# A change to a kernel

A Trainium2 kernel in Tile for eight cores. Each change is traced through the code before it is run; then its result is given, and at the end why.

## The inputs

From the reference program:

~~~python
kernel_name = 'mk_sandwich_d1_jaxref_r8_e312d3'
~~~

The reference program's inputs, by name, type and shape, before any split over the cores:

~~~text
L0_attn_x: bfloat16 [16, 256, 128]
L0_attn_W_qkv: bfloat16 [128, 384]
L0_attn_b_qkv: bfloat16 [384]
L0_attn_W_out: bfloat16 [128, 128]
L0_attn_b_out: bfloat16 [128]
L0_ffn_Wfc_s: bfloat16 [128, 512]
L0_ffn_bfc_s: bfloat16 [512]
L0_ffn_Wproj_s: bfloat16 [512, 128]
L0_ffn_bproj_s: bfloat16 [128]
L0_ffn_Wr: bfloat16 [128, 8]
L0_ffn_Wfc: bfloat16 [8, 128, 512]
L0_ffn_bfc: bfloat16 [8, 512]
L0_ffn_Wproj: bfloat16 [8, 512, 128]
L0_ffn_bproj: bfloat16 [8, 128]
~~~

## The kernel

This version passes the check below.

~~~python
import math
import concourse.bass as bass
import concourse.tile as tile
from concourse import mybir
from concourse.ap import dram_disjoint_views
from concourse.kernels.custom_comms.operand import get_peer_info
from concourse.libnrt import PhysicalAddress, logical_to_physical_core_id
F32 = mybir.dt.float32
F16 = mybir.dt.float16
BF16 = mybir.dt.bfloat16
U32 = mybir.dt.uint32
ALU = mybir.AluOpType
ACT = mybir.ActivationFunctionType
P = 128
D = 128
NB = 2
NT = 4
H = 16
NE = 8
C = 4
HID = C * P
SCALE = 8 ** -0.5
CH = 64
EPS_HI = 134 * 2.0 ** -27
def input_shard_spec():
    return {"L0_attn_x": (("core_a", "core_b", "hbm"), None, None)}
def kernel(tc, ins, outs):
    nc = tc.nc
    out = outs[0]
    x = ins["L0_attn_x"]
    with (
        tc.sbuf_pool(name="const", bufs=1) as cp,
        tc.sbuf_pool(name="wts", bufs=1) as wp,
        tc.sbuf_pool(name="act", bufs=1) as ap,
        tc.sbuf_pool(name="work", bufs=3) as wk,
        tc.psum_pool(name="ph", bufs=2) as ph,
        tc.psum_pool(name="pa", bufs=2) as pa,
        tc.psum_pool(name="py", bufs=2) as py,
    ):
        nc.scalar.preload_act_table_set("natural_log_exp_and_others")
        x_sb = ap.tile([P, NB, 2, D], BF16, name="x_sb")
        xr = x[:, :, :].rearrange("b (p j) d -> b p j d", j=2)
        wqkv = wp.tile([P, 3 * D], BF16, name="wqkv")
        brow = wp.tile([P, 3 * D], BF16, name="brow")
        borow = wp.tile([P, D], BF16, name="borow")
        nc.sync.dma_start(out=x_sb[:, 0, :, :], in_=xr[0])
        for s, eng in enumerate((nc.scalar, nc.sync)):
            eng.dma_start(out=x_sb[64 * s:64 * s + 64, 1, :, :], in_=x[1].rearrange("(i q s) d -> s q i d", i=2, s=2)[s])
        nc.scalar.dma_start(out=wqkv[:], in_=ins["L0_attn_W_qkv"][:, :])
        def zero(t, eng=None):
            (eng or nc.vector).memset(t.bitcast(F32), 0.0)
        zero(brow[:])
        nc.sync.dma_start(out=brow[0:1, :], in_=ins["L0_attn_b_qkv"][None, :])
        onesr = cp.tile([P, P], F16, name="onesr")
        zero(onesr[:])
        nc.vector.memset(onesr[0:1, :], 1.0)
        nc.vector.memset(onesr[64:65, :], 1.0)
        epsd = cp.tile([P, H * 2], BF16, name="epsd")
        zero(epsd[:], nc.gpsimd)
        nc.gpsimd.memset(epsd[0:1, :], EPS_HI)
        nc.gpsimd.memset(epsd[64:65, :], 1e-6 - EPS_HI)
        ident = cp.tile([P, P], F16, name="ident")
        zero(ident[:])
        hblk = cp.tile([P, H], F32, name="hblk")
        nc.vector.memset(hblk[:], 1.0)
        mask01 = cp.tile([P, NB, CH], F16, name="mask01")
        negm = cp.tile([P, NB, CH], BF16, name="negm")
        zero(negm[:])
        zero(borow[:], nc.gpsimd)
        zrow = cp.tile([1, HID], BF16, name="zrow")
        zero(zrow[:], nc.gpsimd)
        wout = wp.tile([P, D], BF16, name="wout")
        nc.sync.dma_start(out=wout[:], in_=ins["L0_attn_W_out"][:, :])
        nc.sync.dma_start(out=borow[0:1, :], in_=ins["L0_attn_b_out"][None, :])
        wrr = wp.tile([P, 2, NE], BF16, name="wrr")
        nc.sync.dma_start(out=wrr[:, 0, :], in_=ins["L0_ffn_Wr"][:, :])
        nc.sync.dma_start(out=wrr[:, 1, :], in_=ins["L0_ffn_Wr"][P - 1:P, :].broadcast_to([P, NE]))
        wraw = wp.tile([P, 9, HID], BF16, name="wraw")
        wlast = wp.tile([P, 9, HID], BF16, name="wlast")
        wfc = [wp.tile([P, HID], F16, name=f"wfc{e}") for e in range(9)]
        wpj = wp.tile([P, 9, C, D], BF16, name="wpj")
        bpj = wp.tile([P, D], BF16, name="bpj")
        zero(bpj[:], nc.gpsimd)
        L = P - 1
        nc.sync.dma_start(out=wlast[L:P, :, :], in_=zrow[:].unsqueeze(1).broadcast_to([1, 9, HID]))
        nc.sync.dma_start(out=wraw[L:P, 1:9, :], in_=ins["L0_ffn_bfc"][None, :, :])
        nc.sync.dma_start(out=wraw[L:P, 0, :], in_=ins["L0_ffn_bfc_s"][None, :])
        for lo, hi in ((0, 2), (2, 5), (5, 8)):
            n = hi - lo
            nc.sync.dma_start(out=wraw[0:L, lo + 1:hi + 1, :], in_=ins["L0_ffn_Wfc"][lo:hi, 0:L, :].rearrange("e k h -> k e h"))
            nc.sync.dma_start(out=wlast[0:L, lo + 1:hi + 1, :],
                              in_=ins["L0_ffn_Wfc"][lo:hi, L:P, :].rearrange("e k h -> k e h").broadcast_to([L, n, HID]))
            nc.sync.dma_start(out=wpj[:, lo + 1:hi + 1, :, :],
                              in_=ins["L0_ffn_Wproj"][lo:hi, :, :].rearrange("e (p c) d -> p e c d", c=C))
        nc.sync.dma_start(out=wraw[0:L, 0, :], in_=ins["L0_ffn_Wfc_s"][0:L, :])
        nc.sync.dma_start(out=wlast[0:L, 0, :], in_=ins["L0_ffn_Wfc_s"][L:P, :].broadcast_to([L, HID]))
        nc.sync.dma_start(out=wpj[:, 0, :, :], in_=ins["L0_ffn_Wproj_s"][:, :].rearrange("(p c) d -> p c d", c=C))
        nc.sync.dma_start(out=bpj[1:9, :], in_=ins["L0_ffn_bproj"][:, :])
        nc.sync.dma_start(out=bpj[0:1, :], in_=ins["L0_ffn_bproj_s"][None, :])
        nc.gpsimd.affine_select(out=ident[:], in_=ident[:], compare_op=ALU.not_equal, fill=1.0, base=0,
                                pattern=[[-1, P]], channel_multiplier=1)
        epsc = cp.tile([P, 1], F32, name="epsc")
        nc.gpsimd.memset(epsc[:], 1e-5)
        lnc = cp.tile([P, 1], F32, name="lnc")
        nc.gpsimd.memset(lnc[:], math.log(2.0 / D))
        for c in range(2):
            sl = slice(c * CH, (c + 1) * CH)
            nc.gpsimd.affine_select(out=negm[sl, 0, :], in_=negm[sl, 0, :], compare_op=ALU.is_ge, fill=-1.0e30, base=0,
                                    pattern=[[1, CH]], channel_multiplier=-1)
        nc.gpsimd.affine_select(out=hblk[:], in_=hblk[:], compare_op=ALU.is_ge, fill=0.0, base=0,
                                pattern=[[-8, H]], channel_multiplier=1)
        nc.gpsimd.affine_select(out=hblk[:], in_=hblk[:], compare_op=ALU.is_ge, fill=0.0, base=7,
                                pattern=[[8, H]], channel_multiplier=-1)
        hsel = cp.tile([P, 4], F32, name="hsel")
        identb = cp.tile([P, P], BF16, name="identb")
        vflat = [ap.tile([P, 2 * H * 2 * 9], F16, name=f"vblk{b}") for b in range(NB)]
        vblk = [v[:].rearrange("p (i h c e) -> p i h c e", i=2, h=H, c=2) for v in vflat]
        for b in range(NB):
            zero(vflat[b][:])
            for c in range(2):
                nc.gpsimd.memset(vblk[b][c * CH:(c + 1) * CH, :, :, c, 8:9], 1.0)
        iota8 = cp.tile([P, NE], F32, name="iota8")
        nc.gpsimd.iota(iota8[:], pattern=[[1, NE]], base=0, channel_multiplier=0,
                       allow_small_or_imprecise_dtypes=True)
        pm = cp.tile([P, 2, 2], F32, name="pm")
        nc.vector.memset(pm[:, 0, :], 0.5)
        nc.vector.memset(pm[:, 1, :], -0.5)
        neghalf = cp.tile([P, NT], F32, name="neghalf")
        nc.gpsimd.memset(neghalf[:], -0.5)
        gate = [ap.tile([P, 2, 9], F32, name=f"gate{b}") for b in range(NB)]
        gh = [ap.tile([P, 2, P], F16, name=f"gh{b}") for b in range(NB)]
        for b in range(NB):
            nc.gpsimd.memset(gate[b][:], 1.0)
            zero(gh[b][:], nc.gpsimd)
        wqs = cp.tile([P, D], F16, name="wqs")
        bqs = cp.tile([P, D], F16, name="bqs")
        nc.gpsimd.tensor_scalar(out=bqs[:], in0=brow[:, 0:D], scalar1=SCALE, scalar2=0.0, op0=ALU.mult, op1=ALU.add)
        nc.gpsimd.tensor_scalar(out=wqs[:], in0=wqkv[:, 0:D], scalar1=SCALE, scalar2=0.0, op0=ALU.mult, op1=ALU.add)
        for c in range(4):
            mv = negm[32 * c:32 * c + 32, 1, :].rearrange("p (s q) -> p s q", s=2)
            nc.gpsimd.affine_select(out=mv, in_=mv, compare_op=ALU.is_ge, fill=-1.0e30, base=-(c % 2),
                                    pattern=[[1, 2], [2, CH // 2]], channel_multiplier=-2)
        def rsqrt_pool(dst, var):
            ve = wk.tile([P, 2], F32, name="ve")
            n = var.shape[1]
            nc.vector.tensor_scalar(out=ve[:, 0:n], in0=var, scalar1=1e-5, scalar2=None, op0=ALU.add)
            nc.gpsimd.tensor_tensor(out=dst, in0=ve[:, 0:n], in1=neghalf[:, 0:n], op=ALU.pow)
        def rsqrt_act(dst, var):
            n = var.shape[1]
            lnv = wk.tile([P, 2], F32, name="lnv")
            nc.scalar.activation(lnv[:, 0:n], var, ACT.Ln, bias=epsc[:])
            nc.scalar.activation(dst, lnv[:, 0:n], ACT.Exp, scale=-0.5)
        x1 = [[ap.tile([P, D], F32, name=f"x1_{b}{i}") for i in range(2)] for b in range(NB)]
        xf = [[ap.tile([P, D], F16, name=f"xf{b}{i}") for i in range(2)] for b in range(NB)]
        for b in range(NB):
            for i in range(2):
                nc.gpsimd.memset(xf[b][i][:, D - 1:D], 1.0)
        xfT = [ap.tile([P, 2 * P], F16, name=f"xfT{b}") for b in range(NB)]
        acc = [[ap.tile([P, D], F32, name=f"acc{b}{i}") for i in range(2)] for b in range(NB)]
        accB = [ap.tile([P, D], F32, name=f"accB{i}") for i in range(2)]
        accBh = [ap.tile([P, D], F16, name=f"accBh{i}") for i in range(2)]
        out0 = ap.tile([P, 2, D], BF16, name="out0")
        out1 = [ap.tile([P, D], BF16, name=f"out1{i}") for i in range(2)]
        wr = wp.tile([P, NE], F16, name="wr")
        S = [dict() for _ in range(NB)]
        def gather(cc, sem, dst, src):
            for arm in tc.SwitchCoreId([mybir.EngineType.Pool]):
                rank = arm.logical % 8
                first = arm.logical - rank
                at = [PhysicalAddress.from_phys(logical_to_physical_core_id(first + r, arm.node_id_4), node_id=arm.node_id_4)
                      for r in range(8)]
                to = get_peer_info(at[rank], at[0])
                for s in range(2):
                    cc.remote_dma(dst[:, rank, s * D:(s + 1) * D], src[64 * s:64 * s + 64, :], remote_sem=sem, pid=to.peer_pid,
                                  routing_id=to.peer_routing_id, dma_engine_mask=to.peer_dma_mask)
                if rank == 0:
                    cc.wait_entry_barrier(synchronizes=[dst[:]])
                    arrivals = sum(bin(get_peer_info(at[r], at[0]).peer_dma_mask).count("1") for r in range(8))
                    cc.wait_inc(sem, 2 * arrivals, acquire=[dst[:]])
        hgs = {}
        ones2 = onesr[:].unsqueeze(1).broadcast_to([P, 2, P])
        def warm(n, pool, tag):
            w = pool.tile([P, 4, P], F32, name=tag)
            for _ in range(n):
                nc.tensor.matmul(w[:], lhsT=onesr[:], rhs=onesr[:].unsqueeze(1).broadcast_to([P, 4, P]), start=True, stop=True)
        def warm_s(b, n):
            for _ in range(n):
                nc.tensor.matmul(S[b]["ko"][:, 288:512], lhsT=onesr[:], rhs=ones2[:, :, 0:112], start=False, stop=True, skip_group_check=True)
        def warm_o(b, n):
            for _ in range(n):
                nc.tensor.matmul(S[b]["ko"][:, 0:256], lhsT=onesr[:], rhs=ones2, start=True, stop=True, skip_group_check=True)
        def ln1_bn(b, i):
            if i == 0:
                S[b]["mv"] = wk.tile([P, 2, 2], F32, name="mv")
                S[b]["rs"] = wk.tile([P, 2], F32, name="rs")
                S[b]["st1"] = [wk.tile([P, 6], F32, name="st", bufs=8) for _ in range(2)]
            nc.vector.bn_stats(out=S[b]["st1"][i][:], in_=x_sb[:, b, i, :])
        def ln1_fin(b):
            for i in range(2):
                nc.vector.bn_aggr(out=S[b]["mv"][:, i, :], in_=S[b]["st1"][i][:])
            rsqrt_act(S[b]["rs"][:], S[b]["mv"][:, :, 1])
        def ln1_apply(b):
            mv, rs = S[b]["mv"], S[b]["rs"]
            xn = wk.tile([P, 2, D], F16, name="xn", bufs=2)
            if b == 0:
                S[1]["tp2"] = S[0]["tp2"] = pa.tile([P, NB, 2, P], F16, name="a")
            tp = S[b]["tp2"][:, b, :, :]
            for i in range(2):
                nc.vector.tensor_scalar(out=xn[:, i, :], in0=x_sb[:, b, i, :], scalar1=mv[:, i, 0:1], scalar2=rs[:, i:i + 1],
                                        op0=ALU.subtract, op1=ALU.mult)
                nc.tensor.transpose(tp[:, i, :], xn[:, i, :], ident[:])
            S[b]["tp"] = tp
        def xnt(b, copy):
            xnT = wk.tile([P, 256], F16, name="xnT", bufs=2)
            if b == 0:
                copy(xnT[:].rearrange("k (p j) -> k j p", j=2), S[b]["tp"])
            else:
                copy(xnT[:].rearrange("k (j c s q) -> k j s c q", j=2, c=2, s=2),
                     S[b]["tp"].rearrange("k j (s c q) -> k j s c q", c=2, s=2))
            S[b]["xnT"] = xnT
        def q_bias(b, q_ps, k_ps, one_bank):
            nc.tensor.matmul(k_ps, lhsT=brow[:, D:2 * D], rhs=ones2, start=True, stop=False, skip_group_check=True)
            nc.tensor.matmul(q_ps, lhsT=bqs[:], rhs=ones2, start=not one_bank, stop=False, skip_group_check=True)
            S[b]["qk"] = [q_ps, k_ps]
        def v_bias(b, v_ps):
            nc.tensor.matmul(v_ps[:], lhsT=onesr[:], rhs=brow[:, 2 * D:3 * D].unsqueeze(1).broadcast_to([P, 2, D]),
                             start=True, stop=False, skip_group_check=True)
            S[b]["v"] = v_ps
        def qk(b):
            xnT, qk_ps = S[b]["xnT"], S[b]["qk"]
            nc.tensor.matmul(qk_ps[0], lhsT=wqs[:], rhs=xnT[:], start=False, stop=True, skip_group_check=True)
            nc.tensor.matmul(qk_ps[1], lhsT=wqkv[:, D:2 * D], rhs=xnT[:], start=False, stop=True, skip_group_check=True)
        def expj(b, j):
            ee = wk.tile([P, 256], F16, name="eej", bufs=2)
            nc.scalar.activation(ee[:], S[b]["qk"][j], ACT.Exp)
            S[b].setdefault("ee", {})[j] = ee[:]
        def expf(b, both):
            ee = wk.tile([P, 2, 256], F16, name="ee", bufs=1)
            nc.scalar.activation(ee[:], both, ACT.Exp)
            S[b]["ee"] = [ee[:, j, :] for j in range(2)]
            S[b]["eef"] = ee[:]
        def vmm(b):
            xnT, v_ps = S[b]["xnT"], S[b]["v"]
            for i in range(2):
                nc.tensor.matmul(v_ps[:, i, :], lhsT=xnT[:, i * P:(i + 1) * P], rhs=wqkv[:, 2 * D:3 * D],
                                 start=False, stop=True, skip_group_check=True)
        def vev(b, c, copy):
            sl = slice(c * CH, (c + 1) * CH)
            copy(vblk[b][sl, :, :, c, 0:8], S[b]["v"][sl, :, :].rearrange("p i (h e) -> p i h e", h=H))
        def ee_min(ee):
            nc.vector.tensor_scalar(out=ee, in0=ee, scalar1=1.0, scalar2=1e-4, op0=ALU.min, op1=ALU.add)
        def feat(b, j):
            nm = "qk"[j] + "T"
            dst = ap.tile([P, 256], F16, name=f"{nm}{b}")
            S[b][nm] = dst
            nc.vector.scalar_tensor_tensor(out=dst[:], in0=S[b]["qk"][j], scalar=1.0001, in1=S[b]["ee"][j],
                                           op0=ALU.add, op1=ALU.max)
        def qx_new(b):
            S[b]["qx"] = ap.tile([P, 4, 256], F16, name=f"qx{b}")
        def qxa(b, j):
            nc.scalar.activation(S[b]["qx"][:, j, :], S[b]["qT"][:], ACT.Copy, scale=hsel[:, j:j + 1])
        def qxv(b, j, eng=None):
            (eng or nc.vector).tensor_scalar(out=S[b]["qx"][:, j, :], in0=S[b]["qT"][:], scalar1=hsel[:, j:j + 1], scalar2=None, op0=ALU.mult)
        def kt(b, pool, tag):
            ko = pool.tile([P, 512], F32, name=tag)
            S[b]["ko"] = ko
            S[b]["o"] = ko[:, 0:288].rearrange("p (h c e) -> p h c e", h=H, c=2)
            ktp = ko[:, 384:512].bitcast(F16).rearrange("p (i n) -> p i n", i=2)
            for i in range(2):
                nc.tensor.transpose(ktp[:, i, :], S[b]["kT"][:, i * P:(i + 1) * P], ident[:])
            S[b]["ktp"] = ktp
        def ktev(b):
            ktok = ap.tile([P, 2, P], F16, name=f"ktok{b}")
            nc.vector.tensor_copy(ktok[:], S[b]["ktp"])
            S[b]["ktok"] = ktok
        def sc_new(b):
            s0 = ph.tile([P, 2, 2, 4, CH], F32, name="h")
            s1 = ph.tile([P, 2, 2, 4, CH], F32, name="h")
            at = [s0[:, 0, :, :, :], s0[:, 1, :, :, :], s1[:, 0, :, :, :], s1[:, 1, :, :, :]]
            S[b]["s"] = {r: at[n] for n, r in enumerate(((0, 1, 2, 3), (1, 2, 3, 0))[b])}
            S[b]["PT"] = [wk.tile([P, 2, 4, CH], F16, name=f"PT{r}", bufs=2) for r in range(4)]
        def sc_mask(b, rs=(2, 3, 1)):
            for r in rs:
                nc.tensor.matmul(S[b]["s"][r], lhsT=identb[:], rhs=negm[:, b, :].unsqueeze(1).broadcast_to([P, 8, CH]), start=True, stop=False, skip_group_check=True)
        def sc(b):
            kT, qx, sps = S[b]["kT"], S[b]["qx"], S[b]["s"]
            for i in range(2):
                for c in range(2):
                    for r in range(4):
                        t0 = i * P + c * CH
                        nc.tensor.matmul(sps[r][c * CH:(c + 1) * CH, i, :, :],
                                         lhsT=kT[32 * r:32 * r + 32, t0:t0 + CH],
                                         rhs=qx[32 * r:32 * r + 32, :, t0:t0 + CH],
                                         start=(r == 0 and i == 0), stop=(i == 1), skip_group_check=True)
        def relu_r(b, r):
            nc.scalar.activation(S[b]["PT"][r][:], S[b]["s"][r], ACT.Relu)
        def relu_i(b, r, i):
            nc.scalar.activation(S[b]["PT"][r][:, i, :, :], S[b]["s"][r][:, i, :, :], ACT.Relu)
        def maskv(b):
            nc.vector.tensor_tensor(out=S[b]["PT"][0][:], in0=S[b]["s"][0],
                                    in1=mask01[:, b, :].unsqueeze(1).unsqueeze(1).broadcast_to([P, 2, 4, CH]), op=ALU.mult)
        def states(b):
            ktok = S[b]["ktok"]
            st_ps = py.tile([P, 3, H, 9], F32, name="y")
            plan = [(0, 0, 0), (1, 0, 0), (2, 0, 0), (2, 1, 0), (1, 0, 1), (2, 0, 1)]
            for n, (g, i, c) in enumerate(plan):
                sl = slice(0, CH) if c == 0 else slice(0, P)
                nc.tensor.matmul(st_ps[:, g, :, :], lhsT=ktok[sl, i, :], rhs=vblk[b][sl, i, :, c, :],
                                 start=(n == 0), stop=(n == len(plan) - 1), skip_group_check=True)
            S[b]["st"] = st_ps
        def stm(b):
            t = wk.tile([P, 3, H, 9], F16, name="stm")
            nc.vector.tensor_tensor(out=t[:], in0=S[b]["st"][:],
                                    in1=hblk[:].unsqueeze(1).unsqueeze(3).broadcast_to([P, 3, H, 9]), op=ALU.mult)
            S[b]["stm"] = t
        def ao(b, groups):
            PT, o_ps = S[b]["PT"], S[b]["o"]
            for r in groups:
                for h in range(4):
                    for i in range(2):
                        nc.tensor.matmul(o_ps[i * CH:(i + 1) * CH, 4 * r + h, :, :], lhsT=PT[r][:, i, h, :],
                                         rhs=vblk[b][:, i, 4 * r + h, :, :], start=False, stop=False, skip_group_check=True)
        def ao_eps(b):
            nc.tensor.matmul(S[b]["o"][:, :, :, 8], lhsT=onesr[:], rhs=epsd[:].rearrange("p (h c) -> p h c", c=2), start=True,
                             stop=False, skip_group_check=True)
        def ao_states(b):
            qT, st, o_ps = S[b]["qT"], S[b]["stm"], S[b]["o"]
            for i in range(2):
                for c in range(2):
                    g = 2 * i + c
                    if g == 0:
                        continue
                    nc.tensor.matmul(o_ps[i * CH:(i + 1) * CH, :, c, :], lhsT=qT[:, g * CH:(g + 1) * CH], rhs=st[:, g - 1, :, :],
                                     start=False, stop=(c == 1), skip_group_check=True)
        def nrm1(b):
            S[b]["rec"] = wk.tile([P, H, 2], F32, name="rec")
            nc.vector.reciprocal(out=S[b]["rec"][:], in_=S[b]["o"][:, :, :, 8])
        def nrm2(b):
            o_sb = wk.tile([P, 2, H, 8], F16, name="o_sb")
            nc.vector.tensor_tensor(out=o_sb[:].rearrange("p c h e -> p h c e"), in0=S[b]["o"][:, :, :, 0:8],
                                    in1=S[b]["rec"][:].unsqueeze(3).broadcast_to([P, H, 2, 8]), op=ALU.mult)
            S[b]["osb"] = o_sb
        def tpo(b):
            o_sb = S[b]["osb"]
            tp = S[b]["ktp"]
            for c in range(2):
                nc.tensor.transpose(tp[:, c, :], o_sb[:, c, :, :].rearrange("p h e -> p (h e)"), ident[:])
            S[b]["tpo"] = tp
        def yp_bias(b):
            y_ps = pa.tile([P, 2, D], F32, name="a")
            nc.tensor.matmul(y_ps[:], lhsT=onesr[:], rhs=borow[:].unsqueeze(1).broadcast_to([P, 2, D]), start=True, stop=False,
                             skip_group_check=True)
            S[b]["yp"] = y_ps
        def ot(b, copy):
            oT = wk.tile([P, 2 * P], F16, name="oT")
            if b == 0:
                copy(oT[:].rearrange("p (i c q) -> p c i q", i=2, c=2), S[b]["tpo"].rearrange("p c (i q) -> p c i q", i=2))
            else:
                copy(oT[:].rearrange("p (i c q) -> p c i q", i=4, c=2), S[b]["tpo"].rearrange("p c (i q) -> p c i q", i=4))
            S[b]["oT"] = oT
        def wo(b):
            oT, y_ps = S[b]["oT"], S[b]["yp"]
            oTj = oT[:].rearrange("p (n j) -> p j n" if b == 0 else "p (j n) -> p j n", j=2)
            for i in range(2):
                nc.tensor.matmul(y_ps[:, i, :], lhsT=oTj[:, i, :], rhs=wout[:], start=False, stop=True, skip_group_check=True)
        def pair(b, m, r):
            mv = wk.tile([P, 2, 2], F32, name="mvp", bufs=4)
            rs = wk.tile([P, 2], F32, name="rsp", bufs=4)
            S[b][m] = [mv[:, i, :] for i in range(2)]
            S[b][m + "t"] = mv
            S[b][r] = [rs[:, i:i + 1] for i in range(2)]
            S[b][r + "t"] = rs
            return mv, rs
        lnp = {}
        def ln_bn(b, m, i, src):
            if i == 0:
                lnp[b, m] = [wk.tile([P, 6], F32, name="st", bufs=8) for _ in range(2)]
            nc.vector.bn_stats(out=lnp[b, m][i][:], in_=src)
        def ln_fin(b, m, r, rsqrt):
            mv, rs = pair(b, m, r)
            for i in range(2):
                nc.vector.bn_aggr(out=mv[:, i, :], in_=lnp[b, m][i][:])
            rsqrt(rs[:], mv[:, :, 1])
        def ln_joint(b, src, m, r, rsqrt=rsqrt_pool):
            for i in range(2):
                ln_bn(b, m, i, src(i))
            ln_fin(b, m, r, rsqrt)
        def vx_eps(b):
            S[b]["vxe"] = ap.tile([P, 2], F32, name=f"vxe{b}")
            nc.vector.tensor_scalar(out=S[b]["vxe"][:], in0=S[b]["mv"][:, :, 1], scalar1=1e-5, scalar2=None, op0=ALU.add)
        def cov(b, i):
            if i == 0:
                S[b]["cov"] = wk.tile([P, 2], F32, name="cov")
            junk = wk.tile([P, D], F32, name="prod", bufs=2)
            nc.vector.scalar_tensor_tensor(out=junk[:], in0=x_sb[:, b, i, :], scalar=S[b]["mv"][:, i, 0:1],
                                           in1=S[b]["yp"][:, i, :], op0=ALU.subtract, op1=ALU.mult,
                                           accum_out=S[b]["cov"][:, i:i + 1])
        def rsqrt_act2(dst, var):
            lnv = wk.tile([P, 2], F32, name="lnv")
            nc.scalar.activation(lnv[:], var, ACT.Ln, bias=epsc[:])
            nc.scalar.activation(dst, lnv[:], ACT.Exp, scale=-0.5)
            S[0]["rs2"] = wk.tile([P, 2], F32, name="rs2", bufs=1)
            nc.scalar.activation(S[0]["rs2"][:], lnv[:], ACT.Exp, scale=-0.5, bias=lnc[:])
        def vy_half(b):
            S[b]["vy"] = wk.tile([P, 2], F32, name="vy")
            nc.vector.tensor_scalar(out=S[b]["vy"][:], in0=S[b]["mvbt"][:, :, 1], scalar1=D / 2.0, scalar2=None, op0=ALU.mult)
        def tt(eng, name, in0, in1, op):
            t = wk.tile([P, 2], F32, name=name)
            eng.tensor_tensor(out=t[:], in0=in0, in1=in1, op=op)
            return t[:]
        def x1_w2(b):
            S[b]["w"] = wk.tile([P, 2], F32, name="xw")
            for i in range(2):
                nc.vector.scalar_tensor_tensor(out=S[b]["w"][:, i:i + 1], in0=S[b]["vy"][:, i:i + 1], scalar=S[b]["rb"][i],
                                               in1=S[b]["cov"][:, i:i + 1], op0=ALU.mult, op1=ALU.add)
        def cov2(b):
            S[b]["c2"] = wk.tile([P, 2], F32, name="c2")
            nc.vector.tensor_scalar(out=S[b]["c2"][:], in0=S[b]["cov"][:], scalar1=2.0 / D, scalar2=None, op0=ALU.mult)
        def x1_rs_act(b):
            S[b]["rc"], lnv = [], [wk.tile([P, 1], F32, name="lnv1") for _ in range(2)]
            for i in range(2):
                nc.scalar.activation(lnv[i][:], S[b]["w"][:, i:i + 1], ACT.Ln, bias=S[b]["vxe"][:, i:i + 1],
                                     scale=S[b]["rs2"][:, i:i + 1])
            for i in range(2):
                rc = wk.tile([P, 1], F32, name="rc1", bufs=4)
                nc.scalar.activation(rc[:], lnv[i][:], ACT.Exp, scale=-0.5)
                S[b]["rc"].append(rc[:])
        def x1_rs_pool(b):
            g, rs = nc.gpsimd, S[b]["rbt"][:]
            w = tt(g, "pw", tt(g, "pt", S[b]["mvbt"][:, :, 1], rs, ALU.mult), S[b]["c2"][:], ALU.add)
            ve = tt(g, "pv", tt(g, "pu", w, rs, ALU.mult), S[b]["vxe"][:], ALU.add)
            rc = wk.tile([P, 2], F32, name="rc2", bufs=1)
            g.tensor_tensor(out=rc[:], in0=ve, in1=neghalf[:, 0:2], op=ALU.pow)
            S[b]["rc"] = [rc[:, i:i + 1] for i in range(2)]
        def x1_cm(b):
            S[b]["cm"] = wk.tile([P, 2], F32, name="cm", bufs=2)
            nc.vector.tensor_tensor(out=S[b]["cm"][:], in0=S[b]["mvbt"][:, :, 0], in1=S[b]["rbt"][:], op=ALU.mult)
        def x1_mc(b):
            mc = tt(nc.vector, "mc", S[b]["cm"][:], S[b]["mv"][:, :, 0], ALU.add)
            S[b]["mc"] = [mc[:, i:i + 1] for i in range(2)]
        def x1_add(b, i):
            nc.vector.scalar_tensor_tensor(out=x1[b][i][:], in0=S[b]["yp"][:, i, :], scalar=S[b]["rb"][i],
                                           in1=x_sb[:, b, i, :], op0=ALU.mult, op1=ALU.add)
        def xf_apply(b, i):
            nc.vector.tensor_scalar(out=xf[b][i][:, 0:D - 1], in0=x1[b][i][:, 0:D - 1], scalar1=S[b]["mc"][i],
                                    scalar2=S[b]["rc"][i], op0=ALU.subtract, op1=ALU.mult)
        def xf_tr(b, i):
            if i == 0:
                S[b]["tpx"] = pa.tile([P, 2 * P], F16, name="a")
            nc.tensor.transpose(S[b]["tpx"][:, i * P:(i + 1) * P], xf[b][i][:], ident[:])
        def xf_ev(b, copy):
            copy(xfT[b][:], S[b]["tpx"][:])
        def xf_ev1(b, i, copy):
            copy(xfT[b][:, i * P:(i + 1) * P], S[b]["tpx"][i])
        def x1_fix(b):
            for i in range(2):
                nc.gpsimd.tensor_scalar(out=x1[b][i][:], in0=x1[b][i][:], scalar1=S[b]["cm"][:, i:i + 1], scalar2=0.0,
                                        op0=ALU.subtract, op1=ALU.add)
        def logits(b):
            lg = pa.tile([P, 2, NE], F32, name="a")
            for i in range(2):
                nc.tensor.matmul(lg[:, i, :], lhsT=xfT[b][:, i * P:(i + 1) * P], rhs=wr[:], start=True, stop=True)
            S[b]["lg"] = lg
        def route_max(b):
            S[b]["mx"] = wk.tile([P, 2, NE], F32, name="mx")
            for i in range(2):
                nc.vector.max(out=S[b]["mx"][:, i, :], in_=S[b]["lg"][:, i, :])
        def route_ix(b):
            S[b]["ix"] = wk.tile([P, 2, NE], U32, name="ix")
            for i in range(2):
                nc.vector.max_index(out=S[b]["ix"][:, i, :], in_max=S[b]["mx"][:, i, :], in_values=S[b]["lg"][:, i, :])
        def route_dd(b):
            S[b]["dd"] = wk.tile([P, 2], F32, name="dd")
            mx = S[b]["mx"]
            nc.vector.tensor_tensor(out=S[b]["dd"][:], in0=mx[:, :, 0], in1=mx[:, :, 1], op=ALU.subtract)
        def route_ixf(b):
            S[b]["ixf"] = wk.tile([P, 2, 2], F32, name="ixf")
            nc.vector.tensor_copy(S[b]["ixf"][:], S[b]["ix"][:, :, 0:2])
        def route1(b):
            route_max(b)
            route_ix(b)
            route_dd(b)
            route_ixf(b)
        def tanh(b):
            th = wk.tile([P, 2], F32, name="th")
            nc.scalar.activation(th[:], S[b]["dd"][:], ACT.Tanh, scale=0.5)
            S[b]["th"] = th
        def route2(b):
            ixf, th = S[b]["ixf"], S[b]["th"]
            oh = wk.tile([P, 2, 2, NE], F32, name="oh")
            nc.vector.tensor_tensor(out=oh[:], in0=iota8[:].unsqueeze(1).unsqueeze(1).broadcast_to([P, 2, 2, NE]),
                                    in1=ixf[:].rearrange("p i k -> p k i").unsqueeze(3).broadcast_to([P, 2, 2, NE]),
                                    op=ALU.is_equal)
            ab = wk.tile([P, 2, 2], F32, name="ab")
            nc.gpsimd.tensor_tensor(out=ab[:], in0=S[b]["th"][:].unsqueeze(1).broadcast_to([P, 2, 2]), in1=pm[:], op=ALU.mult)
            nc.gpsimd.tensor_scalar(out=ab[:], in0=ab[:], scalar1=0.5, scalar2=None, op0=ALU.add)
            nc.gpsimd.tensor_tensor(out=oh[:], in0=oh[:], in1=ab[:].unsqueeze(3).broadcast_to([P, 2, 2, NE]), op=ALU.mult)
            nc.gpsimd.tensor_tensor(out=gate[b][:, :, 1:9], in0=oh[:, 0, :, :], in1=oh[:, 1, :, :], op=ALU.add)
        gTs = {}
        def gate_h(b):
            nc.gpsimd.tensor_copy(gh[b][:, :, 0:9], gate[b][:])
        def gate_tr(b):
            S[b]["gtp"] = pa.tile([P, 2, P], F16, name="a")
            for i in range(2):
                nc.tensor.transpose(S[b]["gtp"][:, i, :], gh[b][:, i, :], ident[:])
        def gate_ev(b, copy):
            gTs[b] = wk.tile([P, 2, P], F16, name="gT", bufs=2)
            copy(gTs[b][:], S[b]["gtp"][:])
        def fc(n, parts=1):
            b, ((e0, i0), (e1, i1)) = units[n]
            h_ps = ph.tile([P, C, 256], F32, name="h")
            if e0 == e1:
                w = 256 // parts
                todo = [(e0, t, t, w) for t in range(0, 256, w)]
            else:
                todo = [(e0, 0, i0 * P, P), (e1, P, i1 * P, P)]
            for e, at, t, w in todo:
                for c in range(C):
                    wsl = wfc[e][:].rearrange("p (q c) -> p c q", c=C)[:, c, :]
                    nc.tensor.matmul(h_ps[:, c, at:at + w], lhsT=wsl, rhs=xfT[b][:, t:t + w], start=True, stop=True)
            hgs[n] = h_ps
        def act(n):
            hg = wk.tile([P, C, 256], F16, name="hg", bufs=7)
            nc.scalar.activation(hg[:], hgs[n][:], ACT.Gelu_apprx_tanh)
            hgs[n] = hg
        yps = {}
        def proj(n, halves=(0, 1), pool=None):
            b, parts = units[n]
            hg = hgs[n]
            y_ps = pa.tile([P, 2, D], F32, name="a") if pool is pa else py.tile([P, 2, D], F32, name="y")
            for k, s in enumerate(halves):
                e, i = parts[s]
                y = y_ps[:, k, :]
                if e == 0:
                    nc.tensor.matmul(y, lhsT=gTs[b][:, i, :], rhs=bpj[:], start=(k == 0), stop=False, skip_group_check=True)
                last = e == 0 and b == 1
                for c in range(C):
                    nc.tensor.matmul(y, lhsT=hg[:, c, s * P:(s + 1) * P], rhs=wpj[:, e, c, :],
                                     start=(e != 0 and c == 0 and k == 0), stop=(c == C - 1 and not last), skip_group_check=True)
                if last:
                    nc.tensor.matmul(y, lhsT=ident[:], rhs=accBh[i][:], start=False, stop=True, skip_group_check=True)
                yps[n, s] = y
        def accum(n, s):
            b, parts = units[n]
            e, i = parts[s]
            y, g, a = yps[n, s], gate[b][:, i, e:e + 1], acc[b][i][:]
            dst, first = a, e == 1
            if b == 1 and e:
                first = e <= 2
                if e % 2:
                    a = accB[i][:]
                    dst = accBh[i][:] if e == 7 else a
            if e == 0:
                nc.vector.tensor_tensor(out=dst, in0=y, in1=a, op=ALU.add)
            elif first:
                nc.vector.tensor_scalar(out=dst, in0=y, scalar1=g, scalar2=None, op0=ALU.mult)
            else:
                nc.vector.scalar_tensor_tensor(out=dst, in0=y, scalar=g, in1=a, op0=ALU.mult, op1=ALU.add)
        def f_center(b, i):
            nc.vector.tensor_scalar(out=acc[b][i][:], in0=acc[b][i][:], scalar1=S[b]["mvd"][i][:, 0:1], scalar2=None,
                                    op0=ALU.subtract)
        def f_out(b, i, dst):
            nc.vector.scalar_tensor_tensor(out=dst, in0=acc[b][i][:], scalar=S[b]["rd"][i], in1=x1[b][i][:], op0=ALU.mult,
                                           op1=ALU.add)
        fst = {}
        def f_out_pool(b, i, dst):
            nc.gpsimd.tensor_scalar(out=acc[b][i][:], in0=acc[b][i][:], scalar1=S[b]["mvd"][i][:, 0:1], scalar2=S[b]["rd"][i],
                                    op0=ALU.subtract, op1=ALU.mult)
            nc.gpsimd.tensor_tensor(out=dst, in0=acc[b][i][:], in1=x1[b][i][:], op=ALU.add)
        def f_stats(b, i):
            st = wk.tile([P, 6], F32, name="st", bufs=8)
            mv = wk.tile([P, 2], F32, name="mvc", bufs=4)
            nc.vector.bn_stats(out=st[:], in_=acc[b][i][:])
            nc.vector.bn_aggr(out=mv[:], in_=st[:])
            S[b].setdefault("mvd", {})[i] = mv[:]
        def f_rs(b, i, rsqrt):
            rd = wk.tile([P, 1], F32, name="rc", bufs=4)
            rsqrt(rd[:], S[b]["mvd"][i][:, 1:2])
            S[b].setdefault("rd", {})[i] = rd[:]
        def back_tables():
            nc.scalar.preload_act_table_set("sqrt_and_others")
        def switch_tables(rc):
            junk = wk.tile([P, 1], F32, name="junk")
            nc.scalar.activation(junk[:], rc, ACT.Gelu_apprx_tanh)
        every0 = ap.tile([P, 8, 2 * D], BF16, name="every0")
        every1 = [ap.tile([64, 8, 2 * D], BF16, name=f"every1{i}") for i in range(2)]
        for t in every1:
            nc.sync.dma_start(out=t[:].rearrange("p (n r) f -> p n (r f)", n=4), in_=x_sb[0:64, :, :, :].rearrange("p b i d -> p (b i d)").unsqueeze(1).broadcast_to([64, 4, HID]))
        views = dram_disjoint_views(out[:, :, :], 3)
        outb0 = views[0].rearrange("(r b) (p j) d -> b p r (j d)", b=NB, j=2)[0]
        outb1 = [views[1 + i].rearrange("(r b) (i q s) d -> b i q r (s d)", b=NB, i=2, s=2)[1][i] for i in range(2)]
        def store1(i):
            nc.sync.dma_start(out=outb1[i], in_=every1[i][:])
        units = [(0, ((e, 0), (e, 1))) for e in (1, 2, 3, 4, 5, 6, 7, 8, 0)]
        units += [(1, ((e, 0), (e + 1, 0))) for e in (1, 3, 5, 7)] + [(1, ((0, 0), (0, 1)))]
        units += [(1, ((e, 1), (e + 1, 1))) for e in (1, 3, 5, 7)]
        def wprep(e):
            nc.gpsimd.tensor_tensor(out=wfc[e][:], in0=wraw[:, e, :], in1=wlast[:, e, :], op=ALU.subtract)
        ET = mybir.EngineType
        with tc.manual_schedule(engines={ET.PE, ET.DVE, ET.Activation, ET.Pool}):
            V, A = nc.vector.tensor_copy, nc.scalar.copy
            warm(6, ph, "h")
            ln1_bn(0, 0)
            ln1_bn(0, 1)
            ln1_fin(0)
            ln1_bn(1, 0)
            sc_new(0)
            ln1_apply(0)
            ln1_bn(1, 1)
            ln1_fin(1)
            q_bias(0, *[S[0]["s"][r][:, 0, :, :].rearrange("p j q -> p (j q)") for r in (2, 0)], False)
            v0 = py.tile([P, 2, D], F32, name="y")
            v1 = pa.tile([P, 2, D], F32, name="a")
            xnt(0, V)
            nc.vector.tensor_copy(identb[:], ident[:])
            nc.vector.tensor_reduce(out=hsel[:], in_=hblk[:].rearrange("p (r j) -> p j r", r=4),
                                    axis=mybir.AxisListType.X, op=ALU.add)
            qk(0)
            v_bias(0, v0[:])
            v_bias(1, v1[:])
            sc_mask(0, (1,))
            expj(0, 0)
            expj(0, 1)
            ln1_apply(1)
            nc.vector.tensor_scalar(out=mask01[:], in0=negm[:], scalar1=-1.0, scalar2=None, op0=ALU.is_ge)
            vmm(0)
            xnt(1, A)
            qk1 = py.tile([P, 2, 256], F32, name="y")
            q_bias(1, qk1[:, 0, :], qk1[:, 1, :], True)
            ee_min(S[0]["ee"][0])
            feat(0, 0)
            qx_new(0)
            ee_min(S[0]["ee"][1])
            qxa(0, 0)
            qxv(0, 1, nc.gpsimd)
            wprep(1)
            qxv(0, 2)
            feat(0, 1)
            qxv(0, 3)
            qk(1)
            sc_mask(0, (2, 3))
            expf(1, qk1[:])
            vev(0, 0, V)
            vev(0, 1, A)
            kt(0, pa, "a")
            ao_eps(0)
            sc(0)
            ktev(0)
            ee_min(S[1]["eef"])
            relu_r(0, 2)
            maskv(0)
            relu_r(0, 3)
            relu_r(0, 1)
            states(0)
            feat(1, 0)
            qx_new(1)
            qxv(1, 3, nc.gpsimd)
            for e in range(2, 6):
                wprep(e)
            stm(0)
            vmm(1)
            qxv(1, 2)
            feat(1, 1)
            qxa(1, 0)
            qxa(1, 1)
            ao(0, (2, 0, 3))
            ao_states(0)
            ao(0, (1,))
            vev(1, 0, A)
            vev(1, 1, A)
            nrm1(0)
            nrm2(0)
            sc_new(1)
            sc_mask(1, (1, 2))
            kt(1, py, "y")
            sc_mask(1, (3,))
            ktev(1)
            vx_eps(0)
            vx_eps(1)
            tpo(0)
            ot(0, V)
            yp_bias(0)
            sc(1)
            wo(0)
            relu_r(1, 1)
            relu_r(1, 2)
            for i in range(2):
                ln_bn(0, "mvb", i, S[0]["yp"][:, i, :])
            ln_fin(0, "mvb", "rb", rsqrt_act2)
            relu_i(1, 3, 0)
            cov(0, 0)
            vy_half(0)
            cov(0, 1)
            x1_w2(0)
            x1_rs_act(0)
            x1_cm(0)
            x1_add(0, 0)
            x1_mc(0)
            x1_add(0, 1)
            relu_i(1, 3, 1)
            switch_tables(S[0]["rc"][1])
            states(1)
            ao_eps(1)
            warm_s(1, 6)
            ao(1, (1, 2))
            warm_s(1, 6)
            nc.vector.tensor_tensor(out=wr[:], in0=wrr[:, 0, :], in1=wrr[:, 1, :], op=ALU.subtract)
            xf_apply(0, 0)
            S[0]["tpx"] = [pa.tile([P, P], F16, name="a") for _ in range(2)]
            tpx = S[0]["tpx"]
            nc.tensor.transpose(tpx[0][:], xf[0][0][:], ident[:])
            xf_apply(0, 1)
            nc.tensor.transpose(tpx[1][:], xf[0][1][:], ident[:])
            xf_ev1(0, 0, V)
            xf_ev1(0, 1, V)
            for e in (6, 7):
                wprep(e)
            maskv(1)
            stm(1)
            fc(0, 2)
            act(0)
            logits(0)
            ao(1, (3,))
            yp_bias(1)
            fc(1)
            ao(1, (0,))
            ao_states(1)
            route_max(0)
            route_ix(0)
            route_dd(0)
            route_ixf(0)
            tanh(0)
            act(1)
            route2(0)
            nrm1(1)
            nrm2(1)
            wprep(8)
            wprep(0)
            mid = {
                1: lambda: wo(1),
                5: lambda: gate_tr(0),
                6: lambda: (xf_ev(1, A), gate_ev(0, A)),
                7: lambda: logits(1),
                8: lambda: tanh(1),
                10: lambda: (gate_tr(1), gate_ev(1, A)),
            }
            def accs(n, between=()):
                accum(n, 0)
                for f in between:
                    f()
                accum(n, 1)
            yp1 = lambda i: S[1]["yp"][:, i, :]
            dve = {
                0: lambda: (tpo(1), gate_h(0), ot(1, V), accs(0)),
                1: lambda: (ln_bn(1, "mvb", 0, yp1(0)), ln_bn(1, "mvb", 1, yp1(1)),
                            ln_fin(1, "mvb", "rb", rsqrt_pool), accs(1), cov(1, 0), cov(1, 1), cov2(1), x1_rs_pool(1)),
                2: lambda: (accs(2), x1_cm(1), x1_add(1, 0), x1_mc(1), x1_add(1, 1)),
                3: lambda: (accs(3), xf_apply(1, 0), xf_apply(1, 1), x1_fix(0), x1_fix(1)),
                7: lambda: (route1(1), accs(7)),
                8: lambda: (route2(1), accs(8)),
            }
            PIECES = 9
            todo = [(n, s) for n in range(PIECES, 18) for s in range(2) if (n, s) != (13, 1)] + [(13, 1)]
            after = {
                9: lambda: (gate_h(1), ln_bn(0, "mvd", 0, acc[0][0][:]), ln_bn(0, "mvd", 1, acc[0][1][:]),
                            ln_fin(0, "mvd", "rd", rsqrt_pool)),
                10: lambda: (f_center(0, 0), f_center(0, 1)),
                11: lambda: (f_out(0, 0, out0[:, 0, :]), f_out(0, 1, out0[:, 1, :])),
                13: lambda: (f_stats(1, 0), f_rs(1, 0, rsqrt_pool), f_out_pool(1, 0, out1[0][:])),
            }
            banks = [py, pa]
            def pieces(n, k):
                now, todo[:] = todo[:k], todo[k:]
                for m, s in now:
                    proj(m, (s,), banks[0])
                    banks.reverse()
                for m, s in now:
                    accum(m, s)
                if n in after:
                    after[n]()
            def slot(n):
                if n == 6:
                    xf_tr(1, 0)
                    xf_tr(1, 1)
                if n + 2 < 18:
                    fc(n + 2)
                if n in mid:
                    mid[n]()
                if n + 2 < 18:
                    act(n + 2)
                if n == 15:
                    back_tables()
                if n < PIECES:
                    proj(n)
                    dve[n]() if n in dve else accs(n)
                else:
                    pieces(n, 1 if n in (12, 14) else 2)
            for n in range(12):
                slot(n)
            with tc.collective(replica_groups=[list(range(8))], shared_outs=[every0[:], every1[0][:], every1[1][:]], sems=3) as cc:
                cc.remote_dma_broadcast_einops(every0[:], out0[:].rearrange("p t d -> p (t d)"), remote_sem=cc.sems[0],
                                               repeat="R p f -> S p R f")
                cc.wait_inc(cc.sems[0], 16, acquire=[every0[:]])
                nc.sync.dma_start(out=outb0, in_=every0[:])
                for n in range(12, 16):
                    slot(n)
                gather(cc, cc.sems[1], every1[0], out1[0])
                store1(0)
                while todo:
                    pieces(16, 2)
                f_stats(1, 1)
                sd = wk.tile([P, 1], F32, name="sd")
                rd = wk.tile([P, 1], F32, name="rc", bufs=4)
                nc.scalar.activation(sd[:], S[1]["mvd"][1][:, 1:2], ACT.Sqrt, bias=epsc[:])
                f_center(1, 1)
                nc.vector.reciprocal(out=rd[:], in_=sd[:])
                S[1]["rd"][1] = rd[:]
                f_out(1, 1, out1[1][:])
                gather(cc, cc.sems[2], every1[1], out1[1])
                store1(1)
~~~

## The check

Each version is built for the chip and then run in the instruction-level simulator with its race detector on. The run must end, and the outputs must be finite and agree with the reference within bounds. A version can fail by a data race, a semaphore race, a deadlock, NaN or inf, wrong values, a read of memory that it has not written, or a refusal by the build. The simulator fills memory that was never written with NaN and refuses most reads of bytes that still belong to an earlier tile. Tile gives a tile its slot at its first write; tiles of one tag take their slots in the order in which the code first writes them, while other ready work may be reordered; a deadlock over slots is found when the kernel is built.

## Change 1, to the kernel above

~~~diff
--- before.py
+++ after.py
@@ -158,6 +158,7 @@
         xfT = [ap.tile([P, 2 * P], F16, name=f"xfT{b}") for b in range(NB)]
         acc = [[ap.tile([P, D], F32, name=f"acc{b}{i}") for i in range(2)] for b in range(NB)]
         accB = [ap.tile([P, D], F32, name=f"accB{i}") for i in range(2)]
+        accAh = ap.tile([P, D], F16, name="accAh")
         accBh = [ap.tile([P, D], F16, name=f"accBh{i}") for i in range(2)]
         out0 = ap.tile([P, 2, D], BF16, name="out0")
         out1 = [ap.tile([P, D], BF16, name=f"out1{i}") for i in range(2)]
@@ -538,7 +539,9 @@
                     nc.tensor.matmul(y, lhsT=hg[:, c, s * P:(s + 1) * P], rhs=wpj[:, e, c, :],
                                      start=(e != 0 and c == 0 and k == 0), stop=(c == C - 1 and not last), skip_group_check=True)
                 if last:
-                    nc.tensor.matmul(y, lhsT=ident[:], rhs=accBh[i][:], start=False, stop=True, skip_group_check=True)
+                    halves_h = [accBh[i]] + ([accAh] if i == 1 else [])
+                    for k, t in enumerate(halves_h):
+                        nc.tensor.matmul(y, lhsT=ident[:], rhs=t[:], start=False, stop=(k == len(halves_h) - 1), skip_group_check=True)
                 yps[n, s] = y
         def accum(n, s):
             b, parts = units[n]
@@ -550,14 +553,18 @@
                 if e % 2:
                     a = accB[i][:]
                     dst = accBh[i][:] if e == 7 else a
+                elif e == 8 and i == 1:
+                    dst = accAh[:]
+            if e == 0 and (b, i) == (1, 1):
+                return
             if e == 0:
                 nc.vector.tensor_tensor(out=dst, in0=y, in1=a, op=ALU.add)
             elif first:
                 nc.vector.tensor_scalar(out=dst, in0=y, scalar1=g, scalar2=None, op0=ALU.mult)
             else:
                 nc.vector.scalar_tensor_tensor(out=dst, in0=y, scalar=g, in1=a, op0=ALU.mult, op1=ALU.add)
-        def f_center(b, i):
-            nc.vector.tensor_scalar(out=acc[b][i][:], in0=acc[b][i][:], scalar1=S[b]["mvd"][i][:, 0:1], scalar2=None,
+        def f_center(b, i, a=None):
+            nc.vector.tensor_scalar(out=acc[b][i][:], in0=acc[b][i][:] if a is None else a, scalar1=S[b]["mvd"][i][:, 0:1], scalar2=None,
                                     op0=ALU.subtract)
         def f_out(b, i, dst):
             nc.vector.scalar_tensor_tensor(out=dst, in0=acc[b][i][:], scalar=S[b]["rd"][i], in1=x1[b][i][:], op0=ALU.mult,
@@ -567,10 +574,10 @@
             nc.gpsimd.tensor_scalar(out=acc[b][i][:], in0=acc[b][i][:], scalar1=S[b]["mvd"][i][:, 0:1], scalar2=S[b]["rd"][i],
                                     op0=ALU.subtract, op1=ALU.mult)
             nc.gpsimd.tensor_tensor(out=dst, in0=acc[b][i][:], in1=x1[b][i][:], op=ALU.add)
-        def f_stats(b, i):
+        def f_stats(b, i, a=None):
             st = wk.tile([P, 6], F32, name="st", bufs=8)
             mv = wk.tile([P, 2], F32, name="mvc", bufs=4)
-            nc.vector.bn_stats(out=st[:], in_=acc[b][i][:])
+            nc.vector.bn_stats(out=st[:], in_=acc[b][i][:] if a is None else a)
             nc.vector.bn_aggr(out=mv[:], in_=st[:])
             S[b].setdefault("mvd", {})[i] = mv[:]
         def f_rs(b, i, rsqrt):
@@ -808,11 +815,11 @@
                 store1(0)
                 while todo:
                     pieces(16, 2)
-                f_stats(1, 1)
+                f_stats(1, 1, yps[13, 1])
                 sd = wk.tile([P, 1], F32, name="sd")
                 rd = wk.tile([P, 1], F32, name="rc", bufs=4)
                 nc.scalar.activation(sd[:], S[1]["mvd"][1][:, 1:2], ACT.Sqrt, bias=epsc[:])
-                f_center(1, 1)
+                f_center(1, 1, yps[13, 1])
                 nc.vector.reciprocal(out=rd[:], in_=sd[:])
                 S[1]["rd"][1] = rd[:]
                 f_out(1, 1, out1[1][:])
~~~

### Trace

1. The hunks in order.
   - Hunk 1 adds `accAh`, a [128,128] F16 tile in pool `act` (bufs=1, own tag, 256 bytes per partition).
   - Hunk 2 alters the tail of `proj` for e=0, b=1. For i=1 a second identity matmul with `rhs=accAh` follows the one with `accBh[1]`, and the stop flag moves to it.
   - Hunk 3 alters `accum`. For b=1, e=8, i=1 the destination becomes `accAh`, and for e=0, b=1, i=1 the function returns before any instruction.
   - Hunk 4 gives `f_center` an optional source.
   - Hunk 5 gives `f_stats` an optional source.
   - Hunk 6 passes `yps[13, 1]`, a PSUM slice, to both.

2. Hunk 1, space. The growth is 256 bytes per partition, so no total is formed. What matters for the new name is its only writer, which is in hunk 3, and its only reader, which is in hunk 2. Their order is settled in steps 5 and 6.

3. Hunk 2, operands and flags. `lhsT=ident[:]` is F16 [128,128] and `rhs=t[:]` is F16 [128,128], so both operands share a dtype and start at partition 0. The output `y` is 128 fp32 columns of one bank.
   Is the name `k` disturbed? The inner `for k, t in enumerate(halves_h)` rebinds the outer `k`. The outer loop takes its next value from its own enumerate, `y = y_ps[:, k, :]` was already formed, and every late call passes a single half. It closes there.
   Accumulation: the group opens with `lhsT=gTs[b][:, i, :], rhs=bpj[:], start=(k == 0)`, which is start=True. That clears the written bits of the bank and sets those of the columns it writes. The later matmuls, both identity ones included, have start=False and add. The arithmetic is sound, provided that the rhs tiles hold data.

4. Which units touch acc[1][1]? The list gives units 0 to 8 for b=0. Then come 9=((1,0),(2,0)), 10=((3,0),(4,0)), 11=((5,0),(6,0)), 12=((7,0),(8,0)), 13=((0,0),(0,1)), 14=((1,1),(2,1)), 15=((3,1),(4,1)), 16=((5,1),(6,1)) and 17=((7,1),(8,1)).
   For i=1 the odd experts run into `accB[1]`, ending with e=7 in `accBh[1]` at accum(17,0). The even ones are e=2 at accum(14,1) (`first`, into acc[1][1]), e=4 at (15,1), e=6 at (16,1) and e=8 at (17,1). The last reads `in1=a`, which is still acc[1][1], and writes `dst = accAh[:]`. For i=0, e=8 at accum(12,1) still goes to acc[1][0], and accum(13,0) still adds it. The sums match in content, so only the order is open.

5. The piece queue. `todo` lists (9,0),(9,1),(10,0),(10,1),(11,0),(11,1),(12,0),(12,1),(13,0),(14,0),(14,1),(15,0),(15,1),(16,0),(16,1),(17,0),(17,1) and last (13,1), which makes 18 entries.
   - Slots 9, 10 and 11 take two each, through (11,1).
   - Slot 12 takes one: (12,0).
   - Slot 13 takes two: (12,1),(13,0).
   - Slot 14 takes one: (14,0).
   - Slot 15 takes two: (14,1),(15,0).

   Twelve are gone and six remain. `while todo: pieces(16, 2)` then takes ((15,1),(16,0)), then ((16,1),(17,0)), then ((17,1),(13,1)).

6. Is `accAh` written before proj(13,1) reads it? Inside `pieces` the first loop is `for m, s in now: proj(m, (s,), banks[0])`. Only after it comes `for m, s in now: accum(m, s)`.
   For the last pair the program order is proj(17,1), proj(13,1), accum(17,1), accum(13,1). The matmul with `rhs=accAh` belongs to proj(13,1). The one write of `accAh` is accum(17,1), traced after it. No memset or other line fills `accAh`: its name occurs at the allocation, in `halves_h` and in `dst = accAh[:]` only.
   Dependencies are taken from the order in which the instructions are traced. So the matmul gets no wait on accum(17,1), and that write instead has to follow the read. So no reordering brings the write forward. The matmul reads a tile that no instruction has written, on every schedule.

7. The contrast with `accBh[1]`, read by the neighbouring matmul: accum(17,0) is in the previous pair, ((16,1),(17,0)), and is therefore traced before proj(13,1). That read is fed. In the kernel before the change, e=8 was also accumulated after proj(13,1), but its sum entered at accum(13,1) on the Vector engine, traced later still. The change moved that use forward across its producer.

8. Could the failure take another form? The tile gets its slot at its first write, which comes after the read, so at the matmul the tile has no data and perhaps no slot. If the read reaches the simulator, it finds either NaN fill or bytes of some earlier owner. Whether the builder stops first is not shown by the printed lines. NaN would spread through y to `bn_stats` and out1[1], but the unwritten read comes before that.

9. Hunks 4 to 6. `f_stats(1, 1, yps[13, 1])` reads PSUM fp32 as the single tensor input of `bn_stats`, and `f_center` reads it as `in0` with an SBUF scalar. The Trainium skill's PSUM page allows a Vector instruction one PSUM tensor input, so both are legal.
   Is the bank taken again? (13,1) is the last piece and no later tile of tags "y" or "a" is written, so the slice stays live. `f_center` writes acc[1][1] in SBUF, and `f_out(1, 1, ...)` reads it. The early return leaves no consumer unfed: accum(13,1) produced only acc[1][1], now replaced. These hunks close.

10. Weighing. One fault is certain: the matmul in proj(13,1) consumes `accAh` ahead of its sole writer accum(17,1), because both fall in one `pieces` pair. It appears as a read of memory never written. A stop over the slot at build, or NaN reported downstream, are weaker alternatives. The forecast is a failure by an unwritten read.

Verdict before the run: it reads memory that it has not written, or goes out of bounds (chance of passing: 3 in 100).

### Result

The version read memory that it had not written, or went out of bounds.

~~~text
concourse.bass_interp.WorkerFailure: Worker process crashed during simulation: 1 (exit code 1), 2 (exit code 1), 3 (exit code 1), 4 (exit code 1), 5 (exit code 1), 6 (exit code 1), 7 (exit code 1), 8 (exit code 1)
Worker 1 raised RuntimeError: Attempt to read data for sbuf tensor accAh_257 (id: 63) accessed memory that's uninitialized
(The other workers' errors are in this exception's `raised`, and on stderr.)
~~~

## Trying a fix

Step 6 found it: `accAh_257` is the tile `accAh`, read uninitialized by the second identity matmul of proj(13,1), traced ahead of accum(17,1). A repair must trace that accumulation first; splitting only the last pair does so and leaves every other pair alone.

~~~diff
--- before.py
+++ after.py
@@ -815,5 +815,5 @@
                 store1(0)
                 while todo:
-                    pieces(16, 2)
+                    pieces(16, 2 if len(todo) > 2 else 1)
                 f_stats(1, 1, yps[13, 1])
                 sd = wk.tile([P, 1], F32, name="sd")
~~~

Six pieces remain, so the calls take 2, 2, 1 and 1. The order becomes proj(17,1), accum(17,1), proj(13,1), and the matmul waits for the write of `accAh`. Pools still alternate per piece, with no extra tile, and no wait runs backwards. The remaining risks are F16 rounding of the even sum and the PSUM sources of `f_stats` and `f_center`, both unproven by the failed run but legal by the code, so a pass is likely. Chance of passing: 92 in 100.

The patched version passed the check.

The run confirms the order: with (17,1) and (13,1) in calls of their own, the read of `accAh` follows its write. The patch cures the fault (not run on a chip). It gives up no part of the change: the Tensor and Vector streams keep their order, and the one added wait is the missing one. Accumulating inside the first loop of `pieces` would be another place to mend. No run tested the PSUM-source hunks alone.

## Why change 1 failed

The rule comes from the code and the message: a matmul such as this one may only read a tile whose writer is traced before it, since a later writer gives it no dependency. The kernel before the change had the same two loops. It was protected because acc[1][1] entered through the Vector add in accum(13,1), traced after accum(17,1).

The output on a chip would be wrong too (not run). The matmul would add whatever bytes `accAh` held. The weighted sum of experts 2, 4, 6 and 8 for i=1 of b=1 would never reach the output, since nothing reads `accAh` later.

The trace in hindsight. The forecast was right, and steps 5 and 6 decided it; both hold. Step 1 counts six hunks, and step 9 follows it, where the diff has five: the edits of `accum` and `f_center` stand in one hunk. Steps 8 and 10 left open whether the builder would stop first or NaN would be reported downstream. The message settles both: the program was built, and the simulator objected at the read itself. Step 9 raised no second fault, and the patched version keeps those PSUM reads and passes.

To carry over. When a sum moves from a Vector add into a matmul that takes it as an operand, unroll the issue loops for the group that holds the matmul and check that the operand's writer is traced before that matmul, not merely before the old add.
